# A change to a kernel

A Trainium2 kernel in raw Bass. Each change is traced through the code before it is run; then its result is given, and at the end why.

## The inputs

From the reference program:

~~~python
kernel_name = 'mk_perceiver_d4_seqx_r8_d1c990'
~~~

The reference program's inputs, by name, type and shape:

~~~text
x: float32 [1, 64, 256]
ctx_2048: float32 [1, 6272, 256]
mask_BxS2_ff1: float32 [1, 6272]
mask_BxSx4224_bf0: bool [1, 64, 528]
L0_xattn_Wq: float32 [256, 256]
L0_xattn_bq: float32 [256]
L0_xattn_Wk: float32 [256, 256]
L0_xattn_bk: float32 [256]
L0_xattn_Wv: float32 [256, 256]
L0_xattn_bv: float32 [256]
L0_xattn_Wqf: float32 [64, 16]
L0_xattn_Wkf: float32 [64, 16]
L0_xattn_Wo: float32 [256, 256]
L0_xattn_bo: float32 [256]
L0_attn_Wqkv: float32 [256, 768]
L0_attn_bqkv: float32 [768]
L0_attn_Wo: float32 [256, 256]
L0_attn_bo: float32 [256]
L0_ffn_router_weight: float32 [8, 256]
L0_ffn_sh_gate: float32 [1024, 256]
L0_ffn_sh_up: float32 [1024, 256]
L0_ffn_sh_down: float32 [256, 1024]
L0_ffn_r_gate: float32 [128, 256]
L0_ffn_r_up: float32 [128, 256]
L0_ffn_r_down: float32 [256, 128]
L1_xattn_Wq: float32 [256, 256]
L1_xattn_bq: float32 [256]
L1_xattn_Wkv: float32 [256, 512]
L1_xattn_bkv: float32 [512]
L1_xattn_Wp: float32 [256, 256]
L1_xattn_bp: float32 [256]
L1_attn_w_qkv: float32 [256, 768]
L1_attn_b_qkv: float32 [768]
L1_attn_w_out: float32 [256, 256]
L1_attn_b_out: float32 [256]
L1_ffn_gate_weight: float32 [8, 256]
L1_ffn_gate_lora_A: float32 [16, 256]
L1_ffn_gate_lora_B: float32 [8, 16]
L1_ffn_gate_up_proj: float32 [8, 256, 256]
L1_ffn_down_proj: float32 [8, 128, 256]
L1_ffn_gup_lora_A: float32 [8, 16, 256]
L1_ffn_gup_lora_B: float32 [8, 256, 16]
L1_ffn_down_lora_A: float32 [8, 16, 128]
L1_ffn_down_lora_B: float32 [8, 256, 16]
L2_xattn_ln_w: float32 [256]
L2_xattn_ln_b: float32 [256]
L2_xattn_wq: float32 [2048, 256]
L2_xattn_wq_scale: float32 []
L2_xattn_q_in_scale: float32 [256]
L2_xattn_wqx: float32 [2048, 256]
L2_xattn_wqx_scale: float32 []
L2_xattn_qx_in_scale: float32 [256]
L2_xattn_wk: float32 [1024, 256]
L2_xattn_wk_scale: float32 []
L2_xattn_k_in_scale: float32 [256]
L2_xattn_wv: float32 [1024, 256]
L2_xattn_wv_scale: float32 []
L2_xattn_v_in_scale: float32 [256]
L2_xattn_w_kv_x: float32 [2048, 256]
L2_xattn_qln_w: float32 [128]
L2_xattn_qln_b: float32 [128]
L2_xattn_kln_w: float32 [128]
L2_xattn_kln_b: float32 [128]
L2_xattn_qxln_w: float32 [128]
L2_xattn_qxln_b: float32 [128]
L2_xattn_kxln_w: float32 [128]
L2_xattn_kxln_b: float32 [128]
L2_xattn_wproj: float32 [256, 4096]
L2_xattn_proj_w_scale: float32 []
L2_xattn_proj_in_scale: float32 []
L2_xattn_proj_smooth: float32 [4096]
L2_attn_Wq: float32 [256, 256]
L2_attn_bq: float32 [256]
L2_attn_Wk: float32 [64, 256]
L2_attn_bk: float32 [64]
L2_attn_Wv: float32 [64, 256]
L2_attn_bv: float32 [64]
L2_attn_Wo: float32 [256, 256]
L2_attn_bo: float32 [256]
L2_ffn_ln1_w: float32 [256]
L2_ffn_ln2_w: float32 [256]
L2_ffn_Wq: float32 [256, 256]
L2_ffn_Wk: float32 [256, 256]
L2_ffn_Wv: float32 [256, 256]
L2_ffn_Wo: float32 [256, 256]
L2_ffn_A: float32 [256, 16]
L2_ffn_B: float32 [16, 1024]
L2_ffn_W_in_base: float32 [1024, 256]
L2_ffn_W_up_base: float32 [1024, 256]
L2_ffn_W_down: float32 [256, 1024]
L3_xattn_wq: float32 [256, 256]
L3_xattn_wk: float32 [256, 256]
L3_xattn_wv: float32 [256, 256]
L3_xattn_wo: float32 [256, 256]
L3_attn_Wq: float32 [256, 256]
L3_attn_bq: float32 [256]
L3_attn_Wk: float32 [256, 256]
L3_attn_bk: float32 [256]
L3_attn_Wv: float32 [256, 256]
L3_attn_bv: float32 [256]
L3_attn_convq_w: float32 [256, 1, 3]
L3_attn_convq_b: float32 [256]
L3_attn_convk_w: float32 [256, 1, 3]
L3_attn_convk_b: float32 [256]
L3_attn_ssm_kernel: float32 [256, 256]
L3_attn_D_skip: float32 [256]
L3_attn_Wo: float32 [256, 256]
L3_attn_bo: float32 [256]
L3_ffn_shared_w1: float32 [2, 256, 176]
L3_ffn_shared_b1: float32 [2, 176]
L3_ffn_shared_w2: float32 [2, 176, 256]
L3_ffn_shared_b2: float32 [2, 256]
L3_ffn_routed_w1: float32 [16, 256, 176]
L3_ffn_routed_b1: float32 [16, 176]
L3_ffn_routed_w2: float32 [16, 176, 256]
L3_ffn_routed_b2: float32 [16, 256]
L3_ffn_centroids: float32 [16, 256]
L3_ffn_bias: float32 [16]
~~~

## The kernel

This version passes the check below. Parts that the changes do not touch are left out, as marked.

~~~python
from contextlib import ExitStack
import numpy as np
import concourse.bass as bass
from concourse import mybir
ALU = mybir.AluOpType
ACT = mybir.ActivationFunctionType
AX = mybir.AxisListType.X
F32 = mybir.dt.float32
BF16 = mybir.dt.bfloat16
U32 = mybir.dt.uint32
T = 64
D = 256
# ... lines 13 to 15 left out
NT = SK // TILE
# ... lines 17 to 23 left out
GROUP = 7
PROB_GROUPS = NT // GROUP
NH = 16
HD = 16
PAIRS = NH // 2
# ... lines 29 to 246 left out
def perceiver(nc, io, first=0, last=11):
# ... lines 248 to 258 left out
    with ExitStack() as stack:
# ... lines 260 to 262 left out
        shared = {
# ... lines 264 to 274 left out
            "scores_psum": (("x1_scores_psum", 3, PAIRS * PARTS), ("x2_scores_psum", 6, GROUPS * NC),
                            ("x3_scores_psum", 9, X3_PAIRS + 1)),
            "scores": (("x1_scores", 3, PAIRS * PARTS), ("x2_scores", 6, GROUPS * NC), ("x3_scores", 9, X3_PAIRS + 1)),
            "exp_bias_ready": (("x1_bias_ready", 3, PAIRS), ("x3_bias_ready", 9, 1)),
            "exp": (("x1_exp", 3, PAIRS * PROB_GROUPS), ("x2_exp", 6, GROUPS * NC), ("x3_exp", 9, X3_PAIRS + 1)),
            "probsT_psum": (("x1_probsT_psum", 3, PAIRS * PROB_GROUPS),
                            ("x3_probsT_psum", 9, X3_PAIRS + 1)),
            "probsT_ready": (("x3_probsT", 9, X3_PAIRS + 1),),
            "weighed": (("x1_weighed", 3, PAIRS * PROB_GROUPS), ("x2_weighed", 6, GROUPS * NC), ("x3_weighed", 9, X3_PAIRS + 1)),
# ... lines 284 to 304 left out
        def sem(name):
            name = shared_by.get(name, name)
            if name not in sems:
                sems[name] = stack.enter_context(nc.semaphore(name))
            return sems[name]
# ... lines 310 to 330 left out
        S = sb("S", [128, SK])
        mask_sb = sb("mask_sb", [TILE, NT])
        sweep_sums = sb("sweep_sums", [128, PAIRS, 34])
# ... lines 334 to 337 left out
        x2_q = sb("x2_q", [128, 128])
# ... lines 339 to 722 left out
        def f1_tensor(pe):
# ... lines 724 to 753 left out
            def turn(n):
                pe.wait_ge(sem("f1_hidden"), since("f1_hidden", n + 1))
                if n >= 2:
                    pe.wait_ge(sem("f1_hT"), since("f1_hT", n - 1))
                for i in range(2):
                    ins = pe.transpose(ps[:, 6 + n % 2, T * i:T * i + T], f1_act[n % 2][:, i, :], C("ident")[0:T, 0:T])
                ins.then_inc(sem("f1_hT_psum"), 1)
# ... lines 761 to 776 left out
            for n in range(1, 4):
                up(n)
                turn(n - 1)
                if n >= 2:
                    down(n - 2)
            turn(3)
# ... lines 783 to 840 left out
            def copy(n):
                act.wait_ge(sem("f1_hT_psum"), since("f1_hT_psum", n + 1))
                act.copy(f1_h[:, 2 * n:2 * n + 2, :], cut(ps[:, 6 + n % 2, 0:2 * T], 2, T)).then_inc(sem("f1_hT"), 1)
# ... lines 844 to 1046 left out
        def f3_tensor(pe):
# ... lines 1048 to 1064 left out
            def turn(n):
                pe.wait_ge(sem("f3_copied"), since("f3_copied", n + 1))
                if n >= 2:
                    pe.wait_ge(sem("f3_relu"), since("f3_relu", n - 1))
                for i in range(2):
                    ins = pe.transpose(ps[0:FH, 3 + n % 2, 128 * i:128 * i + 128], f3_hidden[n % 2][:, FH * i:FH * i + FH], C("ident"))
                ins.then_inc(sem("f3_hT_psum"), 1)
# ... lines 1072 to 1083 left out
            turn(0)
            for n in range(NE // 2):
                if n + 2 < NE // 2:
                    hidden(n + 2)
                if n + 1 < NE // 2:
                    turn(n + 1)
# ... lines 1090 to 1099 left out
            def copy(n):
                dve.wait_ge(sem("f3_hidden_psum"), since("f3_hidden_psum", n + 1))
                dve.tensor_copy(f3_hidden[n % 2], ps[:, 1 + n % 2, 0:FF]).then_inc(sem("f3_copied"), 1)
# ... lines 1103 to 1147 left out
            def copy(n):
                act.wait_ge(sem("f3_hidden_psum"), since("f3_hidden_psum", n + 1))
                act.wait_ge(sem("f3_copied"), since("f3_copied", n))
                act.wait_ge(sem("f3_hT_psum"), since("f3_hT_psum", n - 1))
                act.copy(f3_hidden[n % 2], ps[:, 1 + n % 2, 0:FF]).then_inc(sem("f3_copied"), 1)
# ... lines 1153 to 1285 left out
        def sweep_scalar(act):
# ... lines 1287 to 1319 left out
            total = cut(bank(sw_keys_bank, 256), PAIRS, 32)
# ... lines 1321 to 1324 left out
        def sweep_vector(dve):
# ... lines 1326 to 1331 left out
            def tile(u, pair, buf, s):
# ... lines 1333 to 1354 left out
                turned = 2 * (2 * buf + s)
                out, whole, steps_ = cut(sw_key_out[s], KT, 8, HD), cut(sw_key_int, KT, 8, HD), cut(sw_step, KT, 8)
                for a, b, to in ((8 - turned, 8, 0), (0, 8 - turned, turned)):
# ... lines 1358 to 1395 left out
                tmp = value_tmp[0:TILE, 0:(b - a) * D]
                link(dve, "dve", dve.tensor_tensor(cut(tmp, b - a, D), vals[0:TILE, a:b, :], spread(value_inv, 1, b - a), ALU.mult))
                link(dve, "dve", dve.tensor_scalar(vals_int[:, a:b, :].rearrange("p n d -> p (n d)"), tmp, MAGIC, MAGIC,
                                                   ALU.add, ALU.subtract))
        def sweep_pool(pool):
            pool.memset(sw_value_absmax, 0.0).then_inc(sem("sw_zeros"), 1)
            pool.memset(sweep_sums[:, :, :], 0.0).then_inc(sem("sw_sums_zeros"), 1)
            if runs(0):
                norm_pool(pool, 0)
        SWEEP = (sweep_tensor, sweep_vector, sweep_scalar, sweep_pool)
        SWEEP_LOADS = (sweep_first_load, sweep_loads)
        x0_qT = cut(scratch(0, KT * T), KT, T)
        x0_features = cut(scratch(128, PAIRS * T), PAIRS, T)
        x0_part = scratch(640, D, T).rearrange("p (j e d) -> p j e d", e=2, d=HD)
        x0_den = cut(scratch(896, NH, T), PAIRS, 2)
        def x0_tensor(pe):
            busy(pe, 2, 3)
            norm_tensor(pe, 0)
            busy(pe, 2, 3)
            normT_here(pe, 0)
            weights_here(pe, "x0")
            w = W("x0")
            for o in range(KT):
                for k in range(KT):
                    ins = pe.matmul(ps[:, 0, o * T:(o + 1) * T], w[:, 256 * k + 128 * o:256 * k + 128 * o + 128], xnT[:, k, 0, :],
                                    start=k == 0, stop=k == KT - 1)
            ins.then_inc(sem("x0_qT_psum"), 1)
            busy(pe, 2, 3)
            pe.wait_ge(sem("x0_qT"), 2)
            for j in range(PAIRS):
                ins = pe.matmul(ps[:, 1, j * T:(j + 1) * T], w[:, 512 + 128 * (j % 4):640 + 128 * (j % 4)], x0_qT[:, j // 4, :],
                                start=True, stop=True)
            ins.then_inc(sem("x0_features_psum"), 1)
            busy(pe, 2, 3)
            pe.wait_ge(sem("x0_features"), 1)
            pe.wait_ge(sem("sw_sums"), 4)
            for j in range(PAIRS):
                ins = pe.matmul(ps[0:T, 2, 34 * j:34 * j + 34], x0_features[:, j, :], sweep_sums[:, j, :], start=True, stop=True)
            ins.then_inc(sem("x0_sums_psum"), 1)
            out_tensor(pe, 0, attended, w[:, 1024:1536], "x0")
        def x0_vector(dve):
            value_steps(dve)
            quantise(dve, 0, 1)
            dve.wait_ge(sem("x0_sums_psum"), 1)
            sums = cut(ps[0:T, 2, 0:34 * PAIRS], PAIRS, 34)
            link(dve, "dve", dve.tensor_copy(x0_den, sums[:, :, 32:34]))
            link(dve, "dve", dve.tensor_tensor(x0_part, R("bv0").rearrange("p (j e d) -> p j e d", e=2, d=HD), spread(x0_den, 3, HD), ALU.mult))
            link(dve, "dve", dve.tensor_tensor(x0_part, x0_part, sums[:, :, 0:32].rearrange("p j (e d) -> p j e d", e=2), ALU.add))
            link(dve, "dve", dve.tensor_scalar(x0_den, x0_den, 1e-8, None, ALU.add))
            link(dve, "dve", dve.reciprocal(x0_den, x0_den))
            dve.tensor_tensor(attended[:, :].rearrange("p (j e d) -> p j e d", e=2, d=HD), x0_part, spread(x0_den, 3, HD), ALU.mult)\
               .then_inc(sem("attended"), 1)
            quantise(dve, 2)
            residual_vector(dve, 0, bank(6, D, T), (sem("projected"), outs.index(0) + 1))
        def x0_scalar(act):
            norm_scalar(act, 0)
            act.wait_ge(sem("x0_qT_psum"), since("x0_qT_psum", 1))
            for o in range(KT):
                act.activation(x0_qT[:, o, :], ps[:, 0, o * T:(o + 1) * T], ACT.Identity, bias=V("bq0")[:, o:o + 1])\
                   .then_inc(sem("x0_qT"), 1)
            act.wait_ge(sem("x0_features_psum"), 1)
            act.activation(x0_features, cut(bank(1), PAIRS, T), ACT.Relu).then_inc(sem("x0_features"), 1)
            out_scalar(act, 0)
        def x0_pool(pool):
            pool.wait_ge(sem("sw_value_max"), 2 * NC)
            pool.partition_all_reduce(value_step[:, :], sw_value_absmax, 128, bass.bass_isa.ReduceOp.max).then_inc(sem("value_max"), 1)
            bias_pool(pool, 0, "bo0")
        STAGES[0] = (x0_tensor, x0_vector, x0_scalar, x0_pool)
        x1_scores_of = [S[:, :], back]
        wide_flat = wide[:, :, :].rearrange("p a n -> p (a n)")
        x1_probs = [wide_flat[:, 448 * i:448 * i + 448].bitcast(mybir.dt.int16) for i in range(3)]
        x1_ident = wide_flat[:, 1344:1408].bitcast(BF16)
        x1_row_step, x1_neg_step = wide_flat[:, 1408:1416], wide_flat[:, 1416:1424]
        keys_room = x2_keys[:, :, :].rearrange("p a n -> p (a n)")
        x1_probsT = [cut(keys_room[0:TILE, 448 * i:448 * i + 448].bitcast(BF16), GROUP, 128) for i in range(2)]
        x1_queries = x2_probsT[:, :, :].rearrange("p a n -> p (a n)")
        x1_q, x1_out = sw_key_both[0:T, 0, :], sw_key_both[:, 1, :]
        x1_q_rows = scratch(0, 1024, T)
        x1_absmax, x1_step, x1_inv = x2_q[0:T, 0:16], x2_q[0:T, 16:32], x2_q[0:T, 32:48]
        x1_max, x1_top, x1_total = x2_q[:, 48:53], x2_q[:, 53:54], x2_q[:, 54:55]
# ... lines 1476 to 1482 stand in the diff
        def x1_banks(j, b):
            return 4 * (b % 2) if j == 0 else 0
        def x1_copied(n):
            return sem(f"x1_probsT_ready{n % 2}")
        def x1_copy(eng, copy, j, e):
            n = PROB_GROUPS * j + e
            eng.wait_ge(sem("x1_probsT_psum"), since("x1_probsT_psum", n + 1))
            if n >= 2:
                eng.wait_ge(sem("x1_weighed"), since("x1_weighed", n - 1))
            copy(x1_probsT[n % 2], cut(ps[0:TILE, 4 + n % 2, 0:64 * GROUP].bitcast(mybir.dt.int16), GROUP, 128))\
                .then_inc(x1_copied(n), 1)
        def x1_tensor(pe):
            norm_tensor(pe, 3)
            normT_here(pe, 3)
            weights_here(pe, "x1")
            w = W("x1")
            for k in range(KT):
                ins = pe.matmul(bank(0, D, T), xnT[:, k, 0, :], w[:, D * k:D * k + D], start=k == 0, stop=k == KT - 1)
            ins.then_inc(sem("x1_q_psum"), 1)
            busy(pe, 9, 3)
            pe.wait_ge(sem("x1_q_ready"), since("x1_q_ready", 1))
            for j in range(PAIRS):
                ins = pe.transpose(ps[:, 1, j * T:(j + 1) * T], x1_q_rows[:, 128 * j:128 * j + 128], C("ident")[0:T, 0:T])
            ins.then_inc(sem("x1_qT_psum"), 1)
            pe.wait_ge(sem("x1_ident_ready"), 1)
            busy(pe, 6, 3)
            def scores(j, b):
                if j == 0 and b == 0:
                    pe.wait_ge(sem("x1_tile_ready"), since("x1_tile_ready", 1))
                n = PARTS * j + b
                if j == 0 and b >= 2:
                    pe.wait_ge(sem("x1_scores"), since("x1_scores", b - 1))
                elif j > 0:
                    pe.wait_ge(sem("x1_scores"), since("x1_scores", n))
                at, k = x1_banks(j, b), j // 4
                for q in range(4):
                    g = 32 * ((j + q) % 4)
                    rows_ = slice(g, g + 32)
                    ins = pe.matmul(ps[:, at + q, 0:384], x1_queries[rows_, 128 * j:128 * j + 128], x1_keys[k][rows_, b, :, q, :],
                                    start=True, stop=True)
                if b == PARTS - 1:
                    rows_ = slice(32 * (j % 4), 32 * (j % 4) + 32)
                    ins = pe.matmul(ps[:, at, 384:512], x1_queries[rows_, 128 * j:128 * j + 128], keysT[rows_, k, SK:SK + TILE],
                                    start=True, stop=True)
                ins.then_inc(sem("x1_scores_psum"), 1)
            def turn(j, e):
                n = PROB_GROUPS * j + e
                pe.wait_ge(sem("x1_exp"), since("x1_exp", n + 1))
                if n >= 2:
                    pe.wait_ge(x1_copied(n), n // 2)
                out = ps[0:TILE, 4 + n % 2, 0:64 * GROUP].bitcast(BF16)
                for s in range(GROUP):
                    ins = pe.transpose(out[:, 128 * s:128 * s + 128], x1_probs[n % 3][:, TILE * s:TILE * s + TILE].bitcast(BF16), x1_ident)
                ins.then_inc(sem("x1_probsT_psum"), 1)
            def weigh(j, e):
                n = PROB_GROUPS * j + e
                pe.wait_ge(x1_copied(n), n // 2 + 1)
                if e == 0 and j >= 2:
                    pe.wait_ge(sem("x1_tile_done"), j - 1)
                for s in range(GROUP):
                    ins = pe.matmul(ps[:, 6 + j % 2, 0:32], x1_probsT[n % 2][:, s, :], vals_int[:, x1_tile(GROUP * e + s), 32 * j:32 * j + 32],
                                    start=e == 0 and s == 0, stop=e == PROB_GROUPS - 1 and s == GROUP - 1)
                ins.then_inc(sem("x1_weighed"), 1)
            for b in range(PARTS):
                scores(0, b)
            scores(1, 0)
            for j in range(PAIRS):
                more = j + 1 < PAIRS
                turn(j, 0)
                if j > 0:
                    weigh(j - 1, PROB_GROUPS - 1)
                if more:
                    scores(j + 1, 1)
# ... lines 1556 to 1569 stand in the diff
                turn(j, 6)
                if j + 2 < PAIRS:
                    scores(j + 2, 0)
                weigh(j, 5)
            weigh(PAIRS - 1, PROB_GROUPS - 1)
            out_tensor(pe, 3, attended, w[:, 512:1024], "x1")
        def x1_vector(dve):
            norm_vector(dve, 3)
            q = cut(x1_q, NH, HD)
            dve.wait_ge(sem("x1_q_psum"), since("x1_q_psum", 1))
            link(dve, "dve", dve.tensor_tensor(x1_q, bank(0, D, T), R("q1"), ALU.add))
            link(dve, "dve", dve.tensor_scalar(x1_q, x1_q, 0.25, None, ALU.mult))
            link(dve, "dve", dve.tensor_reduce(x1_absmax, q, AX, ALU.max, apply_absolute_value=True))
            link(dve, "dve", dve.tensor_scalar(x1_step, x1_absmax, 1.0 / 127.0, 1e-8, ALU.mult, ALU.max))
            link(dve, "dve", dve.reciprocal(x1_inv, x1_step))
            link(dve, "dve", dve.tensor_tensor(q, q, spread(x1_inv, 2, HD), ALU.mult))
            dve.tensor_scalar(x1_q_rows.rearrange("p (j r d) -> p j r d", j=PAIRS, r=4), spread(cut(x1_q, PAIRS, 32), 2, 4), MAGIC, MAGIC,
                              ALU.add, ALU.subtract).then_inc(sem("x1_q_ready"), 1)
            by_pair = cut(x1_step, PAIRS, 2)
            for e in range(2):
                link(dve, "dve", dve.tensor_copy(x1_row_step[T * e:T * e + T, :], by_pair[:, :, e]))
            link(dve, "dve", dve.tensor_scalar(x1_neg_step, x1_row_step, -1.0, None, ALU.mult))
            dve.wait_ge(sem("x1_qT_psum"), 1)
            dve.tensor_tensor(x1_queries.rearrange("p (j h t) -> p j h t", j=PAIRS, h=2), spread(cut(bank(1), PAIRS, T), 2, 2),
                              spread(spread(C("two_heads"), 1, PAIRS), 3, T), ALU.mult).then_inc(sem("x1_tile_ready"), 1)
            def score(j, b):
                dve.wait_ge(sem("x1_scores_psum"), since("x1_scores_psum", PARTS * j + b + 1))
                if j >= 2 and b == 0:
                    dve.wait_ge(sem("x1_exp"), since("x1_exp", PROB_GROUPS * (j - 1)))
                at, a, out = x1_banks(j, b), SCORED * TILE * b, x1_scores_of[j % 2]
                ins = dve.tensor_scalar(cut(out[:, a:a + SCORED * TILE], 4, 384), ps[:, at:at + 4, 0:384], 1.0, NEG, ALU.mult, ALU.max,
                                        accum_out=x1_max[:, b:b + 1])
                if b == PARTS - 1:
                    ins.then_inc(sem("untold"), 1)
                    ins = dve.tensor_scalar(out[:, SK - TILE:SK], ps[:, at, 384:512], 1.0, NEG, ALU.mult, ALU.max,
                                            accum_out=x1_max[:, PARTS:PARTS + 1])
                ins.then_inc(sem("x1_scores"), 1)
            def exp_bias(j):
                dve.wait_ge(sem("x1_scores"), since("x1_scores", PARTS * j + PARTS))
                dve.tensor_reduce(x1_top, x1_max, AX, ALU.max).then_inc(sem("x1_top"), 1)
                dve.wait_ge(sem("x1_top"), j + 1)
                dve.tensor_scalar(x1_bias[j % 2], x1_top, x1_neg_step[:, j:j + 1], LN255, ALU.mult, ALU.add)\
# ... lines 1612 to 1617 stand in the diff
            def finish(j):
                dve.wait_ge(sem("x1_total"), j * 2 + 2)
# ... lines 1620 to 1626 stand in the diff
            exp_bias(0)
            for j in range(PAIRS):
                more = j + 1 < PAIRS
                if more:
                    score(j + 1, 0)
# ... lines 1632 to 1648 stand in the diff
            out, step = cut(attended[:, :], PAIRS, 32), cut(value_step[:, :], PAIRS, 32)
            by_tile = cut(x1_out, PAIRS, 32)
            for e in range(2):
                rows_, cols_ = slice(T * e, T * e + T), slice(HD * e, HD * e + HD)
                ins = dve.tensor_tensor(out[:, :, cols_], by_tile[rows_, :, cols_], step[rows_, :, cols_], ALU.mult)
            ins.then_inc(sem("attended"), 1)
            residual_vector(dve, 3, bank(6, D, T), (sem("projected"), outs.index(3) + 1))
        def x1_scalar(act):
            norm_scalar(act, 3)
            act.wait_ge(sem("x1_q_psum"), since("x1_q_psum", 1))
            act.copy(x1_ident, C("ident")).then_inc(sem("x1_ident_ready"), 1)
            def exp(j, e):
                n = PROB_GROUPS * j + e
                if e == 0:
                    act.wait_ge(sem("x1_bias_ready"), since("x1_bias_ready", j + 1))
                if n >= 3:
                    act.wait_ge(sem("x1_probsT_psum"), since("x1_probsT_psum", n - 2))
                a = GROUP * TILE * e
                act.activation(x1_probs[n % 3], x1_scores_of[j % 2][:, a:a + GROUP * TILE], ACT.Exp, scale=x1_row_step[:, j:j + 1],
                               bias=x1_bias[j % 2], accum_out=x1_sum[j % 2][:, e:e + 1]).then_inc(sem("x1_exp"), 1)
# ... lines 1669 to 1676 stand in the diff
            bias_pool(pool, 3, "out1")
        STAGES[3] = (x1_tensor, x1_vector, x1_scalar, x1_pool)
        x2_cat = cut(row_biases[:, 0:2 * NQ * T], 2 * NQ, T)
        x2_queries = row_biases[:, 2048:3072]
        x2_wk = cut(row_biases[:, 3072:3328], KT, GD)
        x2_wv = cut(row_biases[:, 3328:3584], KT, GD)
        x2_dev = wide
        x2_mix = sweep_sums[:, :, :].rearrange("p j d -> p (j d)")[:, 0:D]
        x2_mixT = cut(value_step[:, :], KT, 128)
        x2_const = x2_probsT[:, :, :].rearrange("p a n -> p (a n)")
        x2_max, x2_sum, x2_small = sb("x2_max", [128, NC + 1]), sb("x2_sum", [128, NC + 1]), sb("x2_small", [128, 4])
        x2_eps = sb("x2_eps", [128, 1])
        SCALE2 = float(1 / np.sqrt(GD))
        x2_lnT = cut(scratch(5120, KT * T), KT, T)
        x2_in = scratch(5248, 512).rearrange("p (w k t) -> p w k t", w=4, k=KT)
        x2_inv_scale = scratch(5760, 8)
        x2_raw = scratch(0, 2560)
        x2_square = scratch(2560, 2560)
        x2_v = scratch(2560, 1024, T)
        x2_s, x2_stat = cut(scratch(3584, 512), GROUPS, T), scratch(5776, 16)
        x2_coreT = scratch(4096, 1024, T)
        x2_sq_cols = ((0, 1024, 0), (1024, 1536, 1), (1536, 2560, 2))
        x2_mean_w = scratch(5800, 16)
        x2_std = scratch(5816, 256, 10)
        x2_running = wide[:, 2, :]
        x2_lanes_top = attendedT[:, :, :].rearrange("p k t -> p (k t)")
        x2_top, x2_diag = [xnT[:, k, :, :].rearrange("p a t -> p (a t)") for k in range(KT)]
        x2_tile_const = keysT[:, 1, 0:128]
        x2_var, x2_inv = cut(x2_max[:, 0:2 * SUB], 2, SUB), cut(x2_sum[:, 0:2 * SUB], 2, SUB)
        x2_dev_flat = x2_dev[:, :, :].rearrange("p a n -> p (a n)")
        x2_inv_smooth = x2_dev_flat[:, 1024:1024 + 2 * NQ]
        x2_narrow, x2_power = x2_keys[:, 0, :].bitcast(BF16), x2_keys[:, 1, :].bitcast(BF16)
        x2_rounded = (0, NQ, 2 * NQ - 2)
        x2_mean = sw_value_part[:, 0:1].bitcast(BF16)[:, 0:1]
        def high_half(c):
            return x2_dev[:, c % 2, 0:width(c)].bitcast(BF16).rearrange("p (n h) -> p n h", h=2)[:, :, 1]
        x2_low = [sw_key_both[:, i, :].bitcast(BF16) for i in range(2)]
        ctxT = keysT[:, :, TILE:]
        ctx_and_ones = vals_room[0:TILE, :].rearrange("p (n d) -> p n d", n=NT)
        ctxN = ctx_and_ones[:, :, 0:D]
        def x2_tensor(pe):
            norm_tensor(pe, 6.5, xr)
            busy(pe, 10, 3)
            pe.wait_ge(sem("x2_in_ready"), since("x2_in_ready", 1))
            blocks = [(name, which, b) for name, which in (("x2_q0", 0), ("x2_q1", 0), ("x2_k", 1), ("x2_qx0", 2), ("x2_qx1", 2))
                      for b in range(2)]
            def turn_block(j):
                pe.wait_ge(sem("x2_block"), j + 1)
                for h in range(4):
                    ins = pe.transpose(psf[:, 256 * j + T * h:256 * j + T * h + T], wide[0:T, j % 3, 128 * h:128 * h + 128], C("ident")[0:T, 0:T])
                    if h == 0 and j % 2:
                        ins.then_inc(weights_used, 1)
                ins.then_inc(sem("x2_block_turned"), 1)
            for j, (name, which, b) in enumerate(blocks):
                weights_here(pe, name)
                if which == 1 and b == 0:
                    pe.wait_ge(sem("x2_in_ready"), since("x2_in_ready", 2))
                if j >= 2:
                    pe.wait_ge(sem("x2_block"), j - 1)
                for k in range(KT):
                    ins = pe.matmul(ps[0:T, 5 + j % 2, :], x2_in[:, which, k, :], W(name)[:, 1024 * k + 512 * b:1024 * k + 512 * b + 512],
                                    start=k == 0, stop=k == KT - 1)
                ins.then_inc(sem("x2_block_psum"), 1)
                if j >= 1:
                    turn_block(j - 1)
            turn_block(len(blocks) - 1)
            weights_here(pe, "x2_v")
            for c in range(2):
                for k in range(KT):
                    ins = pe.matmul(ps[0:T, 5 + c, :], x2_in[:, 3, k, :], W("x2_v")[:, 1024 * k + 512 * c:1024 * k + 512 * c + 512],
                                    start=k == 0, stop=k == KT - 1)
            ins.then_inc(sem("x2_heads_psum"), 1)
            for c, copied in enumerate((1, 1, 2, 3, 3)):
                pe.wait_ge(sem("x2_raw"), since("x2_raw", copied))
                pe.matmul(bank(c), C("centre128"), x2_raw[:, 512 * c:512 * c + 512], start=True, stop=True).then_inc(sem("x2_centre_psum"), 1)
            pe.wait_ge(sem("x2_heads_psum"), since("x2_heads_psum", 1))
            pe.sem_inc(weights_used, 1)
            busy(pe, 8, 7)
            for c in range(10):
                pe.wait_ge(sem("x2_square"), since("x2_square", c // 2 + 1))
# ... lines 1757 to 1800 left out
            def weigh(g, c):
                if c == 0 and not (isinstance(g, int) and g == 0):
                    pe.wait_ge(sem("x2_mix"), g)
                pe.wait_ge(sem("x2_exp"), since("x2_exp", g * NC + (c + 1)))
                for s in range(subs(c)):
                    a = CHUNK * c + TILE * s
                    ins = pe.matmul(bank(6, D + 1), S[:, a:a + TILE], ctx_and_ones[:, SUB * c + s, :],
                                    start=c == 0 and s == 0, stop=c == NC - 1 and s == subs(c) - 1)
                ins.then_inc(sem("x2_weighed"), 1)
# ... lines 1810 to 1860 left out
            def step(scored, weighed, ahead):
                for c in range(NC):
                    if weighed is not None:
                        weigh(weighed, c)
# ... lines 1865 to 2108 left out
        def x2_scalar(act):
# ... lines 2110 to 2119 left out
            for (a, b, i), turned in zip(x2_sq_cols, (4, 6, 10)):
                act.wait_ge(sem("x2_block_turned"), turned)
# ... lines 2122 to 2222 left out
        def x3_tensor(pe):
# ... lines 2224 to 2252 left out
            def turn(p):
                pe.wait_ge(sem("x3_exp"), since("x3_exp", p + 1))
                if p >= 2:
                    pe.wait_ge(sem("x3_probsT"), since("x3_probsT", p - 1))
                b = 4 + p % 2
                if p == X3_PAIRS:
                    pe.transpose(ps[0:TILE, b, 0:T], x3_rest[:, 0:TILE], C("ident")[0:T, 0:T])
                    ins = pe.transpose(ps[0:T, b, T:2 * T], x3_rest[:, TILE:TILE + T], C("ident")[0:T, 0:T])
                else:
                    for s in range(SUB):
                        a = CHUNK * p + TILE * s
                        ins = pe.transpose(ps[:, b, 128 * s:128 * s + 128], S[:, a:a + TILE], C("ident"))
                ins.then_inc(sem("x3_probsT_psum"), 1)
            def weigh(p):
                pe.wait_ge(sem("x3_probsT"), since("x3_probsT", p + 1))
                probsT = x2_probsT[:, p % 2, :]
                if p == X3_PAIRS:
                    pe.matmul(ps[0:T, 0, 0:D], probsT[:, 0:T], ctxN[:, NT - 1, :], start=False, stop=False, skip_group_check=True)
                    ins = pe.matmul(ps[0:T, 0, 0:D], probsT[0:T, T:2 * T], x3_v, start=False, stop=True, skip_group_check=True)
                else:
                    for s in range(SUB):
                        for e in range(2):
                            ins = pe.matmul(ps[rows_of(e), 0, 0:D], probsT[:, 128 * s + T * e:128 * s + T * e + T], ctxN[:, SUB * (2 * p + e) + s, :],
                                            start=p == 0 and s == 0, stop=e == 1 and p == X3_PAIRS - 1 and s == SUB - 1, skip_group_check=True)
                ins.then_inc(sem("x3_weighed"), 1)
            turn(0)
            for p in range(1, X3_PAIRS + 1):
                turn(p)
                weigh(p - 1)
            weigh(X3_PAIRS)
# ... lines 2283 to 2448 left out
~~~

## The check

Each version is built for the chip and then run in the instruction-level simulator with its race detector on. The run must end, and the outputs must be finite and agree with the reference within bounds. A version can fail by a data race, a semaphore race, a deadlock, NaN or inf, wrong values, a read of memory that it has not written, or a refusal by the build. The simulator fills memory that was never written with NaN and refuses most reads of bytes that still belong to an earlier tile.

## Change 1, to the kernel above

~~~diff
--- before.py
+++ after.py
@@ -1476,7 +1476,8 @@
         x1_bias = [x2_q[:, 56 + p:57 + p] for p in range(2)]
         x1_sum = [x2_q[:, 64 + 8 * p:64 + 8 * p + PROB_GROUPS] for p in range(2)]
         x1_keys = [keysT[:, k, TILE:TILE + PARTS * SCORED * TILE].rearrange("p (b i q n) -> p b i q n", b=PARTS, i=3, q=4) for k in range(KT)]
-        X1_BY_ACT = (1, 4)
+        X1_BY_ACT = {2: (1,), 5: (3,), 6: (5,)}
+        X1_COPIED_BY_ACT = (1, 3, 5, 6)
         def x1_tile(t):
             b, r = t // SCORED, t % SCORED
             return t if b == PARTS else SCORED * b + 4 * (r % 3) + r // 3
@@ -1556,14 +1557,14 @@
                 turn(j, 1)
                 weigh(j, 0)
                 turn(j, 2)
+                weigh(j, 1)
                 if more:
                     scores(j + 1, 2)
-                weigh(j, 1)
                 turn(j, 3)
                 weigh(j, 2)
+                turn(j, 4)
                 if more:
                     scores(j + 1, 3)
-                turn(j, 4)
                 weigh(j, 3)
                 turn(j, 5)
                 weigh(j, 4)
@@ -1612,6 +1613,8 @@
                    .then_inc(sem("x1_bias_ready"), 1)
             def inverse_sum(j):
                 dve.wait_ge(sem("x1_exp"), since("x1_exp", PROB_GROUPS * (j + 1)))
+                if j > 0:
+                    dve.wait_ge(sem("x1_tile_done"), j)
                 dve.tensor_reduce(x1_total, x1_sum[j % 2], AX, ALU.add).then_inc(sem("x1_total"), 1)
                 dve.wait_ge(sem("x1_total"), j * 2 + 1)
                 dve.reciprocal(x1_total, x1_total).then_inc(sem("x1_total"), 1)
@@ -1620,7 +1623,7 @@
                 dve.wait_ge(sem("x1_weighed"), since("x1_weighed", PROB_GROUPS * (j + 1)))
                 dve.tensor_scalar(x1_out[:, 32 * j:32 * j + 32], ps[:, 6 + j % 2, 0:32], x1_total, None, ALU.mult).then_inc(sem("x1_tile_done"), 1)
             def copy(j, e):
-                if e not in X1_BY_ACT:
+                if e not in X1_COPIED_BY_ACT:
                     x1_copy(dve, dve.tensor_copy, j, e)
             for b in range(PARTS):
                 score(0, b)
@@ -1632,17 +1635,15 @@
                 copy(j, 0)
                 if more:
                     score(j + 1, 1)
+                copy(j, 2)
                 if j > 0:
                     finish(j - 1)
-                copy(j, 2)
                 if more:
                     score(j + 1, 2)
-                copy(j, 3)
+                copy(j, 4)
                 if more:
                     score(j + 1, 3)
                     exp_bias(j + 1)
-                copy(j, 5)
-                copy(j, 6)
                 inverse_sum(j)
             finish(PAIRS - 1)
             dve.wait_ge(sem("x1_tile_done"), PAIRS)
@@ -1669,8 +1670,11 @@
             for j in range(PAIRS):
                 for e in range(PROB_GROUPS):
                     exp(j, e)
-                    if e - 1 in X1_BY_ACT:
-                        x1_copy(act, act.copy, j, e - 1)
+                    if e == 0 and j > 0:
+                        x1_copy(act, act.copy, j - 1, PROB_GROUPS - 1)
+                    for turned in X1_BY_ACT.get(e, ()):
+                        x1_copy(act, act.copy, j, turned)
+            x1_copy(act, act.copy, PAIRS - 1, PROB_GROUPS - 1)
             out_scalar(act, 3)
         def x1_pool(pool):
             norm_pool(pool, 3)
~~~

### Trace

1. The diff in order.
 - `X1_BY_ACT` becomes the dict `{2: (1,), 5: (3,), 6: (5,)}`, and `X1_COPIED_BY_ACT = (1, 3, 5, 6)` is new.
 - `x1_tensor`: `weigh(j, 1)` moves ahead of `scores(j + 1, 2)`, and `turn(j, 4)` ahead of `scores(j + 1, 3)` (banks 0-3, 4/5, 6/7).
 - `inverse_sum`: adds a wait `x1_tile_done >= j` for j > 0 before `x1_total` is rewritten.
 - `copy` on the vector queue filters by the new tuple.
 - Vector loop: `copy(j, 2)` goes ahead of `finish(j - 1)`, copy 4 takes the place of 3, and calls 5 and 6 go.
 - Scalar loop: copies by dict, `copy(j - 1, 6)` after `exp(j, 0)`, and one copy after the loop.

2. Constants. The loop reaches `turn(j, 6)` and `weigh(PAIRS - 1, PROB_GROUPS - 1)`, and PAIRS = 8. PROB_GROUPS = 7 fits NT = 49 = 7·7. PARTS = 4 fits `scores(j + 1, 3)` followed by `scores(j + 2, 0)`. So n = 7j + e runs 0..55.

3. Is every copy issued exactly once? The vector queue filters to e = 0, 2, 4 and calls just those. The scalar queue does e = 1 (after exp 2), 3 (after exp 5), 5 (after exp 6), and e = 6 after `exp(j+1, 0)`, or after the loop for j = 7. That is 3·8 + 4·8 = 56 copies, 28 on each parity semaphore. The last wait is `n // 2 + 1` = 28 at n = 55. The counts match.

4. Can a parity semaphore be raised out of order, as its copies come from both queues? Take n = 6 (scalar) and n = 8 (j=1, e=1, scalar), or n = 5 (scalar) and n = 7 (vector). Copy 7 waits `x1_weighed >= 6`, so weigh 5 is complete; weigh 5 waited for `x1_copied(5)` >= 3, which needs copies 1, 3 and 5. Copy 7 then makes 4. In general copy n+2 follows weigh n, which follows copy n. No other increment can meet the wait.

5. Buffers under the same chain. `x1_probsT[n % 2]` is rewritten by copy n after weigh n-2. Bank `4 + n % 2` is rewritten by turn n only after `x1_copied(n) >= n // 2`, meaning copy n-2 has read it. Scalar and vector copies may overlap for n and n+1, but those use banks 4 and 5. The Trainium skill's PSUM page makes collisions a matter of the same bank and quadrant, so distinct banks are clean. Probabilities in `x1_probs[n % 3]` still wait for turn n-3.

6. Does the first trip, j = 0, deadlock? The PE does scores(0,0..3), then scores(1,0) after `x1_scores` 4. Vector has done score(0,·) and exp_bias(0). Exp 0, 1, 2 need no turn. Turn 0 runs, then scores(1,1) after vector score(1,0). Turn 1; weigh 0 needs vector copy 0, next on that queue. Turn 2; weigh 1 needs scalar copy 1, which stands after exp 2 and needs turn 1. Scores(1,2) needs score(1,1), which follows copy 0. Turn 3 needs exp 3 (turn 0) and copy 1. Weigh 2 needs copy 2, after score(1,1). Turn 4 needs exp 4 (turn 1) and copy 2. Scores(1,3) needs score(1,2), after copy 2. Weigh 3 needs scalar copy 3, behind exp 5, which needs turn 2. All are available.

7. The rest of that trip: turn 5 needs exp 5 and copy 3. Weigh 4 needs vector copy 4 (turn 4, weigh 2). Turn 6 needs exp 6 (turn 3) and copy 4. Scores(2,0) needs score(1,3), after copy 4, and scores(1,3) is already issued. Weigh 5 needs copy 5, after exp 6, needing turn 5 and weigh 3. The trip ends.

8. Middle trip j = 3, n = 21..27. Exp 21 needs bias 4, which vector gave at the end of trip 2 after score(3,3), itself not waiting for copy 20. Scalar then copies 20: turn 20 ran, weigh 18 ran. Turn 21 needs exp 21 and copy 19 (after exp 20, before exp 21). Weigh 20 needs copy 20. Is there a cycle through `scores(4, 1)`? It needs vector score(4,0), which waits `x1_exp` 21, i.e. exp(2,6) only. Turn 22 needs exp 22 and copy 20, both ahead on scalar. Weigh 21 needs vector copy 21 and `x1_tile_done >= 2`; finish(1) ran in trip 2. Turn 23, weigh 22 (copy 22 after exp 23, with weigh 20 done), then scores(4,2) follow as in step 6.

9. Does moving `finish(2)` behind copy 23 block? Copy 23 needs turn 23 and weigh 21, neither of which asks for finish(2). Finish(2) needs `x1_total` 6, reached by inverse_sum(2), and weighed 21, i.e. weigh 20, before turn 22. Score(4,2) then frees scores(4,3), which the PE reaches after turn 25 (exp 25 and copy 23). Vector copy 25 needs turn 25, which no longer sits behind scores(4,3).

10. Is the new wait in `inverse_sum(j)` satisfiable? In vector trip j, finish(j-1) precedes it, bringing `x1_tile_done` to j: 1 at j = 1, 3 at j = 3, 7 at j = 7. It needs no later vector instruction. It also orders finish's read of `x1_total` before the reduce that overwrites it. The two 1-per-step `x1_total` increments are still waited for as 2j+1 and 2j+2.

11. Last trip j = 7: no scores. Vector: copies 49, 51, finish(6), copy 53, inverse_sum(7) on exp 56. Scalar: exp 49, copy 48, …, exp 55, copy 54, then copy 55, needing turn 55 and weigh 53. The PE's final weigh 55 needs copy 55. Vector `finish(7)` waits weighed 56. Scalar reaches `out_scalar` only after issuing copy 55, so nothing ahead of it needs that stage.

12. Do other hazards lose a removed ordering? `x1_sum[j % 2]` is rewritten by exp(j+2, ·) after bias j+3, given after inverse_sum(j). `x1_bias` of j+1 follows score(j+1,0)'s wait on exp 7j. Banks 6/7: `weigh(j, 0)` keeps its `x1_tile_done >= j - 1`, and finish(j-1) reads the other bank from the one group j uses. Banks 0-3 are rewritten only after `x1_scores >= n`. Later reuse of banks 4/5 follows weighs 54 and 55, which waited for copies 54 and 55.

13. Is the moved operand legal? Scalar `act.copy` from int16 PSUM into int16-sized SBUF is the same instruction form for e = 6 as for e = 1. The ScalarE read of PSUM may be of any dtype by the Trainium skill's PSUM page, and the destination is SBUF. Rounding cannot enter: with the `LN255` bias these integers are at most 255, exact in the bf16 destination. Shared totals such as `("x1_weighed", 3, PAIRS * PROB_GROUPS)` remain at 56.

14. Weighed: no fault was found. The riskiest new access is scalar copy(j-1, 6), delayed behind exp(j, 0) and sharing parity semaphores with vector copies. The line `eng.wait_ge(sem("x1_weighed"), since("x1_weighed", n - 1))` closes its order, and bias j coming before any need of that copy closes the cycle. The body of `out_scalar` is left out, a small residue. The forecast is a pass.

Verdict before the run: it passes the check (chance of passing: 92 in 100).

### Result

The version passed the check. It also gave the right result on a Trainium2 chip.

## Why change 1 passed

A near version failed with a data race:

~~~text
RaceCondition: Single-core race (core 0)
WRITE(x2_q) without proper synchronization with prior op READ(x2_q) which is DVE instruction #674, but this WRITE is only synchronized with DVE instructions through #673.
Prior Instruction I-5584 : DVE TensorScalarPtr wait:S[weighed]>=49 out=[dt.float32@sw_key_out_set+448:[[512, 128], [1, 32]]] in=[dt.float32@ps_set+3072:[[4096, 128], [1, 32]], dt.float32@x2_q_set+54:[[128, 128], [1, 1]]] op0=AluOpType.mult reverse0=False op1=AluOpType.bypass reverse1=False apply_transpose=False is_tensor_scalar_addr=False is_scalar_tensor_tensor=False is_tensor_tensor_scan=False negate_second_output=False  update:S[x1_tile_done]++1
[cut]
~~~

From that version to this one:

~~~diff
--- before.py
+++ after.py
@@ -1614,4 +1614,6 @@
             def inverse_sum(j):
                 dve.wait_ge(sem("x1_exp"), since("x1_exp", PROB_GROUPS * (j + 1)))
+                if j > 0:
+                    dve.wait_ge(sem("x1_tile_done"), j)
                 dve.tensor_reduce(x1_total, x1_sum[j % 2], AX, ALU.add).then_inc(sem("x1_total"), 1)
                 dve.wait_ge(sem("x1_total"), j * 2 + 1)
~~~

The fragile place is `x1_total`, the single column `x2_q[:, 54:55]`. `finish(j - 1)` reads it, and the reduce in `inverse_sum(j)` overwrites it on the same queue. By the message, queue order alone does not count: the write must be synchronized with the earlier read.

On trips with `more`, `exp_bias(j + 1)` waits for `x1_scores` from scores issued after the finish, which covers it. The last trip has only copy 49, copy 51, `finish(6)`, copy 53 and `inverse_sum(7)`. Copy 53 waits for turn 53, which waits for copy 51. That copy stands before `finish(6)`, so it is likely #673.

The near version's message names `wait:S[weighed]>=49`, offset 3072 (bank 6) and `x2_q_set+54`: that is `finish(6)`, #674. Its unnamed partner is likely the reduce of `inverse_sum(7)`. The added `dve.wait_ge(sem("x1_tile_done"), j)` waits at j = 7 for `finish(6)`'s own increment, and cannot block because that finish is already issued.

The earlier kernel had no such line. There copies 51, 52, 54 and 55 followed `finish(6)`. Copy 54 waits for turn 54, which waits for copy 52 and so covers the finish.

The trace in hindsight. Step 10 decided it: the new wait "orders finish's read of `x1_total` before the reduce that overwrites it". It did not show that only the last trip depends on this, and step 14 ranked the scalar copy of e = 6 as riskier.

Step 12 is false in "Banks 0-3 are rewritten only after `x1_scores >= n`". For j = 0 the wait is `b - 1`, so `scores(0, 2)` has n = 2 but waits for 1; that suffices, because `scores(0, 1)` used banks 4 to 7.

Step 12 on later reuse of banks 4/5, and step 11 on `out_scalar`, rested on left-out lines. The pass settles both for the checker, and the correct chip run shows no harm there.

To carry over. When a copy is moved ahead of a read of a reused one-column scalar, or later copies leave that queue, check in the last trip, where the score and bias waits are absent, which wait still covers that read before the column is overwritten.
